# A change to a kernel

A Trainium2 kernel in Tile for eight cores. Each change is traced through the code before it is run; then its result is given, and at the end why.

## The inputs

From the reference program:

~~~python
kernel_name = 'mk_recurrent_d2_jaxref_r8_a2907b'
~~~

The reference program's inputs, by name, type and shape, before any split over the cores:

~~~text
L0_attn_inputs: bfloat16 [16, 512, 128]
L0_attn_Wq: bfloat16 [128, 128]
L0_attn_bq: bfloat16 [128]
L0_ffn_phi_w: bfloat16 [2048, 128]
L0_ffn_phi_b: bfloat16 [2048]
L0_ffn_expert_w: bfloat16 [64, 128, 128]
L0_ffn_expert_b: bfloat16 [64, 128]
L1_attn_W_in: bfloat16 [128, 128]
L1_attn_W_ig: bfloat16 [128, 128]
L1_attn_b_ig: bfloat16 [128]
L1_attn_W_rg: bfloat16 [128, 128]
L1_attn_b_rg: bfloat16 [128]
L1_attn_lam: bfloat16 [128]
L1_attn_W_out: bfloat16 [128, 128]
L1_attn_h0: bfloat16 [1, 1, 128]
L1_attn_norm_w: bfloat16 [128]
L1_ffn_W_r: bfloat16 [128, 128]
L1_ffn_W_k: bfloat16 [128, 128]
L1_ffn_W_v: bfloat16 [128, 128]
L1_ffn_mu_r: bfloat16 [128]
L1_ffn_mu_k: bfloat16 [128]
~~~

## The kernel

This version passes the check below.

~~~python
import numpy as np
import ml_dtypes
from concourse import mybir, bass
from concourse.libnrt import PhysicalAddress, get_dma_mask_from_physical, logical_to_physical_core_id
AF = mybir.ActivationFunctionType
ALU = mybir.AluOpType
AX = mybir.AxisListType
F32 = mybir.dt.float32
BF = mybir.dt.bfloat16
I32 = mybir.dt.int32
ENG = mybir.EngineType
SQD = float(1.0 / np.sqrt(np.float32(128.0)))
def input_shard_spec():
    ax = ("core_a", "core_b", "hbm")
    return {
        "L0_attn_inputs": (ax, None, None),
        "L0_ffn_expert_w": (ax, None, None),
        "L0_ffn_expert_b": (ax, None),
    }
def _table():
    k = np.arange(128)
    ident = np.eye(128)
    zd = (k[:, None] % 4 == np.arange(4)[None, :]).astype(np.float32)
    zc = (k[:, None] // 4 == np.arange(32)[None, :]).astype(np.float32)
    cent = np.eye(128) - 1.0 / 128
    avg = np.full((128, 128), 1.0 / 128)
    ones = np.ones((128, 128))
    sel = np.zeros((128, 256))
    for i in range(2):
        for m in range(128):
            sel[4 * i + m % 4, 128 * i + m] = 1.0
    return np.concatenate([ident, zd, zc, ones, cent, avg, sel], axis=1).astype(ml_dtypes.bfloat16)
def kernel(tc, ins, outs):
    nc = tc.nc
    V, S, G, T = nc.vector, nc.scalar, nc.gpsimd, nc.tensor
    out = outs[0]
    groups = [list(range(8))]
    table = nc.inline_tensor(_table(), name="ctab")
    with (
        tc.sbuf_pool(name="sb", bufs=1) as sb,
        tc.sbuf_pool(name="wk", bufs=2) as wk,
        tc.psum_pool(name="pl", bufs=2) as pl,
        tc.psum_pool(name="pt", bufs=2) as pt,
        tc.psum_pool(name="pz", bufs=2) as pz,
        tc.psum_pool(name="px", bufs=2) as px,
    ):
        with tc.manual_schedule(engines={ENG.PE, ENG.DVE, ENG.Activation, ENG.Pool}):
            wrm = sb.tile([128, 256], BF, name="wrm")
            G.memset(wrm[:], 0.0)
            xt = sb.tile([128, 8, 128], BF, name="xt")
            xv = ins["L0_attn_inputs"].rearrange("b (p t) d -> p b (t d)", t=4)
            ph = sb.tile([128, 16, 128], BF, name="ph")
            phv = ins["L0_ffn_phi_w"].rearrange("(j p) d -> p j d", p=128)
            ct = sb.tile([128, 804], BF, name="ct")
            for b, eng in enumerate((nc.sync, S)):
                eng.dma_start(out=xt[:, 4 * b:4 * b + 4, :].rearrange("p t d -> p (t d)"), in_=xv[:, b, :])
            for g in range(2):
                S.dma_start(out=ph[:, 4 * g:4 * g + 4, :], in_=phv[:, 4 * g:4 * g + 4, :])
            S.preload_act_table_set("natural_log_exp_and_others")
            nc.sync.dma_start(out=ct[:, 0:292], in_=table[:, 0:292])
            pbr = sb.tile([16, 128], BF, name="pbr")
            nc.sync.dma_start(out=pbr[:], in_=ins["L0_ffn_phi_b"].rearrange("(j p) -> j p", j=16))
            for g in range(2, 4):
                nc.sync.dma_start(out=ph[:, 4 * g:4 * g + 4, :], in_=phv[:, 4 * g:4 * g + 4, :])
            vec = sb.tile([5, 128], BF, name="vec")
            names = ("L0_attn_bq", "L1_attn_b_ig", "L1_attn_b_rg", "L1_attn_lam", "L1_attn_h0", "L1_attn_norm_w", "L1_ffn_mu_r", "L1_ffn_mu_k")
            def load_row(i, tile, row):
                src = ins[names[i]]
                src = src[0] if names[i] == "L1_attn_h0" else src[:].unsqueeze(0)
                nc.sync.dma_start(out=tile[row:row + 1, :], in_=src)
            vec3 = sb.tile([3, 128], BF, name="vec3")
            for i in range(3):
                load_row(5 + i, vec3, i)
            wst = sb.tile([128, 7, 128], BF, name="wst")
            for i, nm in enumerate(("L1_attn_W_in", "L1_attn_W_ig", "L1_attn_W_rg", "L1_attn_W_out", "L1_ffn_W_r", "L1_ffn_W_k", "L1_ffn_W_v")):
                nc.sync.dma_start(out=wst[:, i, :], in_=ins[nm][:, :])
            for i in range(5):
                load_row(i, vec, i)
            wq = sb.tile([128, 128], BF, name="wq")
            nc.sync.dma_start(out=wq[:], in_=ins["L0_attn_Wq"][:, :])
            nc.sync.dma_start(out=ct[:, 292:804], in_=table[:, 292:804])
            ew = sb.tile([128, 8, 128], BF, name="ew")
            nc.sync.dma_start(out=ew[:], in_=ins["L0_ffn_expert_w"].rearrange("n d h -> d n h"))
            eb = sb.tile([8, 128], BF, name="eb")
            nc.sync.dma_start(out=eb[:], in_=ins["L0_ffn_expert_b"][:, :])
            pbrow = sb.tile([1, 2048], BF, name="pbrow")
            nc.sync.dma_start(out=pbrow[:], in_=ins["L0_ffn_phi_b"][:].unsqueeze(0))
            ident = ct[:, 0:128]
            zdm = ct[:, 128:132]
            zcm = ct[:, 132:164]
            ones = ct[:, 164:292]
            cent = ct[:, 292:420]
            avg = ct[:, 420:548]
            sel = ct[0:8, 548:804]
            eps5 = sb.tile([128, 1], F32, name="eps5")
            G.memset(eps5[:], 1e-5)
            eps6 = sb.tile([128, 1], F32, name="eps6")
            G.memset(eps6[:], 1e-6)
            eps16 = sb.tile([128, 1], F32, name="eps16")
            G.memset(eps16[:], 16e-6)
            onep = sb.tile([128, 1], F32, name="onep")
            G.memset(onep[:], 1.0 + 1e-6)
            eps8 = sb.tile([128, 1], F32, name="eps8")
            G.memset(eps8[:], 1e-8)
            mhalf = sb.tile([128, 8], F32, name="mhalf")
            G.memset(mhalf[:], -0.5)
            identf = sb.tile([128, 128], F32, name="identf")
            ttm = sb.tile([128, 2, 516], BF, name="ttm")
            G.memset(ttm[:], 0.0)
            VV = sb.tile([128, 8, 128], BF, name="VV")
            xTs = []
            for b in range(2):
                xT = sb.tile([128, 4, 130], BF, name=f"xT{b}")
                G.memset(xT[:, :, 0:2], 0.0)
                xTs.append(xT)
            xn = sb.tile([128, 8, 128], BF, name="xn")
            mv = sb.tile([128, 8, 2], F32, name="mv")
            rstd = sb.tile([128, 8], F32, name="rstd")
            lnv = sb.tile([128, 8], F32, name="lnv")
            xnT = sb.tile([128, 1024], BF, name="xnT")
            phB = sb.tile([128, 16, 128], BF, name="phB")
            pbT = sb.tile([128, 16], F32, name="pbT")
            st0 = sb.tile([128, 8, 6], F32, name="st0")
            pbp = sb.tile([16, 32, 4], BF, name="pbp")
            wp = pl.tile([128, 256], F32, tag="l", name="wp")
            def warm(n):
                for i in range(n):
                    T.matmul(wp[:], wrm[:, 0:128], wrm[:], start=True, stop=True)
            warm(14)
            def stats(ts):
                for t in ts:
                    V.bn_stats(st0[:, t, :], xt[:, t, :])
                for t in ts:
                    V.bn_aggr(mv[:, t, :], st0[:, t, :])
            def norm(b):
                sl = slice(4 * b, 4 * b + 4)
                S.activation(lnv[:, sl], mv[:, sl, 1], AF.Ln, bias=eps5[:])
                S.activation(rstd[:, sl], lnv[:, sl], AF.Exp, scale=-0.5)
            def xnorm(b):
                for t in (4 * b + 3, 4 * b, 4 * b + 1, 4 * b + 2):
                    eng = G if t == 7 else V
                    eng.tensor_scalar(xn[:, t, :], xt[:, t, :], mv[:, t, 0:1], rstd[:, t:t + 1], ALU.subtract, ALU.mult)
            def xturn(b):
                tp = px.tile([128, 512], BF, tag="x")
                for t in range(4):
                    T.transpose(tp[:, 128 * t:128 * t + 128], xn[:, 4 * b + t, :], ident)
                V.tensor_copy(xnT[:, 512 * b:512 * b + 512], tp[:])
            def phiturn(g, eng):
                tp = pt.tile([128, 4, 128], BF, tag="t")
                for j in range(4):
                    T.transpose(tp[:, j, :], ph[:, 4 * g + j, :], ident)
                o, i_ = phB[:, 4 * g:4 * g + 4, :].rearrange("d j (p l) -> d j l p", l=4), tp[:].rearrange("d j (l p) -> d j l p", l=4)
                if eng is S:
                    S.copy(o, i_)
                else:
                    V.tensor_copy(o, i_)
            fs = sb.tile([128, 5], F32, name="fs")
            fa = sb.tile([128, 1], F32, name="fa")
            fm = sb.tile([1, 1], F32, name="fm")
            fi = sb.tile([1, 1], I32, name="fi")
            stats(range(0, 4))
            norm(0)
            phiturn(0, S)
            warm(4)
            stats(range(4, 6))
            xnorm(0)
            stats(range(6, 8))
            xturn(0)
            norm(1)
            G.tensor_copy(pbp[:], pbr[:].rearrange("j (l p) -> j p l", l=4))
            bp = pz.tile([128, 16], BF, tag="z")
            T.transpose(bp[:], pbp[:].rearrange("j p l -> j (p l)"), ident[0:16, 0:16])
            S.copy(pbT[:], bp[:])
            xnorm(1)
        EB = sb.tile([128, 16, 1024], BF, name="EB")
        XS = sb.tile([128, 8, 256], BF, name="XS")
        XR = sb.tile([128, 8, 256], BF, name="XR")
        YA = sb.tile([128, 8, 256], BF, name="YA")
        OG = [[sb.tile([128, 8, 256], BF, name=f"OG{b}{h}") for h in range(2)] for b in range(2)]
        with tc.collective(replica_groups=groups, shared_outs=[XR[:], YA[:], OG[0][0][:], OG[0][1][:], OG[1][0][:], OG[1][1][:]], sems=6) as cc:
            dds = {}
            xps_ = {}
            def logits(j, hs=(0, 1)):
                for h in hs:
                    lp = pl.tile([128, 512], F32, tag="l")
                    T.matmul(lp[:], phB[:, j, :], xnT[:, 512 * h:512 * h + 512], start=True, stop=True)
                    S.activation(EB[:, j, 512 * h:512 * h + 512], lp[:], AF.Exp, bias=pbT[:, j:j + 1])
            def turn(j, n=8, zs=(0,)):
                dds.setdefault(j, [])
                for z0 in zs:
                    tp = pt.tile([128, n, 128], BF, tag="t", name=f"tp{j}{z0}")
                    zt = pz.tile([128, 4 * n], F32, tag="z", name=f"zt{j}{z0}")
                    for z in range(n):
                        e = EB[:, j, 128 * (z0 + z):128 * (z0 + z) + 128]
                        T.transpose(tp[:, z, :], e, ident)
                        T.matmul(zt[:, 4 * z:4 * z + 4], e, zdm, start=True, stop=True)
                    rd = wk.tile([128, 4 * n], BF, tag="rd", name=f"rd{j}{z0}")
                    with nc.allow_low_precision(reason="reciprocal of the group sum, a bf16 factor"):
                        V.reciprocal(rd[:], zt[:])
                    dd = wk.tile([128, n, 128], BF, tag=f"dd{n}", name=f"dd{j}{z0}")
                    V.tensor_tensor(dd[:].rearrange("z t (p l) -> z t p l", l=4), tp[:].rearrange("z t (p l) -> z t p l", l=4),
                                    rd[:].rearrange("z (t l) -> z t l", l=4).unsqueeze(2).broadcast_to([128, n, 32, 4]), ALU.mult)
                    dds[j] += [dd[:, z, :] for z in range(n)]
            def gatherx(j):
                if j % 2 == 0:
                    xps_[0] = px.tile([128, 2, 128], F32, tag="x", name=f"xp{j}")
                dd = dds.pop(j)
                for z in range(8):
                    T.matmul(xps_[0][:, j % 2, :], xn[:, z, :], dd[z], start=(z == 0), stop=(z == 7))
                if j % 2 == 1:
                    S.copy(XS[:, j // 2, :], xps_[0][:].rearrange("d j f -> d (j f)"))
            QT = sb.tile([128, 1024], BF, name="QT")
            QN = sb.tile([128, 1024], BF, name="QN")
            vc = sb.tile([128, 9], F32, name="vc")
            def qkv(k):
                b = k // 2
                bs = slice(512 * b, 512 * b + 512)
                if k == 0:
                    vps2 = pz.tile([128, 5], BF, tag="z")
                    T.transpose(vps2[:], vec[:], ident[0:5, 0:5])
                    V.tensor_copy(vc[:, 0:5], vps2[:])
                    V.tensor_scalar(vc[:, 8:9], vps2[:, 0:1], -SQD, None, ALU.mult)
                qp = px.tile([128, 512], BF if k % 2 else F32, tag="x", name=f"qp{k}")
                if k % 2 == 0:
                    T.matmul(qp[:], wq[:], xnT[:, bs], start=True, stop=True)
                    S.activation(QT[:, bs], qp[:], AF.Identity, bias=vc[:, 0:1])
                    V.tensor_scalar(QN[:, bs], qp[:], -SQD, vc[:, 8:9], ALU.mult, ALU.add)
                else:
                    for t in range(4):
                        T.transpose(qp[:, 128 * t:128 * t + 128], QT[:, 512 * b + 128 * t:512 * b + 128 * t + 128], ident)
                    S.copy(VV[:, 4 * b:4 * b + 4, :], qp[:].rearrange("p (t d) -> p t d", t=4))
            wT = sb.tile([128, 9, 128], BF, name="wT")
            hb = sb.tile([128, 2], F32, name="hb")
            la = sb.tile([128, 1], F32, name="la")
            c4 = sb.tile([128, 1], F32, name="c4")
            omu = sb.tile([128, 2], F32, name="omu")
            def weights(k):
                if k == 0:
                    V.tensor_scalar(hb[:], vc[:, 1:3], 0.5, None, ALU.mult)
                    V.tensor_scalar(la[:], vc[:, 3:4], -80.0, None, ALU.max)
                    S.activation(la[:], la[:], AF.Exp, scale=-1.0)
                elif k == 1:
                    V.tensor_scalar(la[:], la[:], 1.0, None, ALU.add)
                    V.reciprocal(la[:], la[:])
                elif k == 2:
                    S.activation(la[:], la[:], AF.Ln, bias=eps8[:])
                else:
                    V.tensor_scalar(c4[:], la[:], 4.0, None, ALU.mult)
            wps_ = {}
            def weights2(k):
                if k == 0:
                    vps3 = pz.tile([128, 3], BF, tag="z")
                    T.transpose(vps3[:], vec3[:], ident[0:3, 0:3])
                    V.tensor_copy(vc[:, 5:8], vps3[:])
                    wps_[0] = px.tile([128, 8, 128], BF, tag="x", name="wps")
                    for i in range(7):
                        T.transpose(wps_[0][:, i, :], wst[:, i, :], ident)
                    V.tensor_scalar(omu[:], vc[:, 6:8], -1.0, 1.0, ALU.mult, ALU.add)
                    return
                wps = wps_[0]
                if k == 1:
                    V.tensor_scalar(wT[:, 0, :], wps[:, 0, :], 0.5, None, ALU.mult)
                    V.tensor_copy(wT[:, 1:3, :], wps[:, 1:3, :])
                    S.activation(wT[:, 4, :], wps[:, 4, :], AF.Copy, scale=vc[:, 6:7])
                    S.activation(wT[:, 5, :], wps[:, 4, :], AF.Copy, scale=omu[:, 0:1])
                else:
                    V.tensor_scalar(wT[:, 3, :], wps[:, 3, :], vc[:, 5:6], None, ALU.mult)
                    V.tensor_copy(wT[:, 8, :], wps[:, 6, :])
                    S.activation(wT[:, 6, :], wps[:, 5, :], AF.Copy, scale=vc[:, 7:8])
                    S.activation(wT[:, 7, :], wps[:, 5, :], AF.Copy, scale=omu[:, 1:2])
            pE = [sb.tile([128, 4, 512], BF, name=f"pE{b}") for b in range(2)]
            pT = [sb.tile([128, 4, 4, 128], BF, name=f"pT{b}") for b in range(2)]
            mxs = [sb.tile([128, 4], F32, name=f"mx{b}") for b in range(2)]
            rsum = [sb.tile([128, 4], F32, name=f"rsum{b}") for b in range(2)]
            sps = {}
            def eprob(b, i, pool, tag, now=True):
                sp = pool.tile([128, 512], F32, tag=tag, name=f"sp{b}{i}")
                T.matmul(sp[:], QN[:, 512 * b + 128 * i:512 * b + 128 * i + 128], QT[:, 512 * b:512 * b + 512], start=True, stop=True)
                sps[b, i] = sp
                if now:
                    emin(b, i)
            def emin(b, i):
                V.tensor_reduce(mxs[b][:, i:i + 1], sps[b, i][:], AX.X, ALU.min)
            def eexp(b, i):
                S.activation(pE[b][:, i, :], sps.pop((b, i))[:], AF.Exp, scale=-1.0, bias=mxs[b][:, i:i + 1], accum_out=rsum[b][:, i:i + 1])
            ets = {}
            def eturn(b, h, pool=None, tag="t"):
                tp = (pool or pt).tile([128, 2, 4, 128], BF, tag=tag, name=f"et{b}{h}")
                for i in range(2):
                    for k in range(4):
                        T.transpose(tp[:, i, k, :], pE[b][:, 2 * h + i, 128 * k:128 * k + 128], ident)
                ets[b, h] = tp
            def eturned(b, h, eng=V):
                tp = ets.pop((b, h))
                o = pT[b][:, 2 * h:2 * h + 2, :, :]
                if eng is S:
                    S.copy(o, tp[:])
                else:
                    V.tensor_copy(o, tp[:])
            def safety(q):
                if q < 4:
                    jk = wk.tile([128, 512], BF, tag="jq")
                    pq = ph[:, 4 * q:4 * q + 4, :].rearrange("p j d -> p (j d)")
                    V.scalar_tensor_tensor(jk[:], pq, 16.0, pq, ALU.mult, ALU.mult, accum_out=fs[:, q:q + 1])
                elif q == 4:
                    jk = wk.tile([128, 512], BF, tag="jq")
                    S.activation(jk[:, 0:16], pbT[:], AF.Square, accum_out=fs[:, 4:5])
                    V.tensor_copy(identf[:], ident)
                elif q == 5:
                    V.tensor_reduce(fa[:], fs[:], AX.X, ALU.add)
                elif q == 6:
                    fp = pz.tile([1, 128], F32, tag="z")
                    T.transpose(fp[:], fa[:], identf[:])
                    V.reduce_max(fm[:], fp[:], axis=AX.X)
                    V.tensor_scalar(fi[:], fm[:], 400.0, None, ALU.is_ge)
            zps = {}
            def zmm(b, ts):
                if b not in zps:
                    zps[b] = pz.tile([128, 4, 32], F32, tag="z", name=f"zp{b}")
                for t in ts:
                    for j in range(16):
                        T.matmul(zps[b][:, t, :], EB[:, j, 512 * b + 128 * t:512 * b + 128 * t + 128], zcm, start=(j == 0), stop=(j == 15))
            with tc.manual_schedule(engines={ENG.PE, ENG.DVE, ENG.Activation, ENG.Pool}):
                logits(0, (0,))
                logits(1, (0,))
                xturn(1)
                logits(0, (1,))
                logits(1, (1,))
                for j in range(16):
                    if j < 15:
                        turn(j)
                    else:
                        turn(15, 4, (0, 4))
                    if j < 3:
                        phiturn(j + 1, V)
                    if 13 <= j < 15:
                        eexp(0, j - 13)
                    if j + 2 < 16:
                        logits(j + 2)
                    if j >= 1:
                        gatherx(j - 1)
                    if j < 3:
                        weights2(j)
                    if 3 <= j < 10:
                        safety(j - 3)
                    if 8 <= j < 12:
                        qkv(j - 8)
                    if 9 <= j < 13:
                        weights(j - 9)
                    if j == 12:
                        eprob(0, 0, px, "x")
                    elif j == 13:
                        eprob(0, 1, pz, "z")
                eprob(0, 2, pl, "l", now=False)
                eprob(0, 3, pl, "l", now=False)
                gatherx(15)
                eprob(1, 0, px, "x", now=False)
                emin(0, 2)
                eexp(0, 2)
                emin(0, 3)
                zmm(0, (0,))
                eprob(1, 1, pz, "z", now=False)
                zmm(0, (1, 2, 3))
            rv = nc.values_load(fi[:], min_val=0, max_val=1)
            with tc.If(rv):
                lg = wk.tile([128, 2048], F32, tag="lg", bufs=1)
                ls = wk.tile([128, 2048], F32, tag="ls", bufs=1)
                cb = wk.tile([128, 2048], BF, tag="cb", bufs=1)
                xs = wk.tile([128, 2048], F32, tag="xs", bufs=1)
                V.memset(xs[:], 0.0)
                full = lambda a: a[:].rearrange("z (j p l) -> z j p l", j=16, l=4)
                with tc.For_i(0, 1024, 128) as t0:
                    for q in range(4):
                        lp = pl.tile([128, 512], F32, tag="l")
                        T.matmul(lp[:], xnT[:, bass.ds(t0, 128)], phB[:, 4 * q:4 * q + 4, :], start=True, stop=False)
                        T.matmul(lp[:].rearrange("z (j p l) -> z j p l", j=4, l=4), ones[0:1, :],
                                 pbrow[:, 512 * q:512 * q + 512].rearrange("o (j l p) -> o j p l", j=4, l=4), start=False, stop=True)
                        V.tensor_copy(lg[:, 512 * q:512 * q + 512], lp[:])
                    for d in range(2):
                        if d == 0:
                            red = lambda a: a[:].rearrange("z (j p l) -> z j l p", j=16, l=4)
                            n, sh = 64, lambda a: a[:].rearrange("z (j l) -> z j l", l=4).unsqueeze(2).broadcast_to([128, 16, 32, 4])
                            ax = AX.X
                        else:
                            red = lambda a: a[:].rearrange("z (j p l) -> z p j l", j=16, l=4)
                            n, sh = 32, lambda a: a[:].unsqueeze(1).unsqueeze(3).broadcast_to([128, 16, 32, 4])
                            ax = AX.XY
                        m = wk.tile([128, n], F32, tag=f"fm{d}", bufs=1)
                        mo = m[:] if d else m[:].rearrange("z (j l) -> z j l", l=4)
                        V.tensor_reduce(mo, red(lg), ax, ALU.max)
                        V.tensor_tensor(full(ls), full(lg), sh(m), ALU.subtract)
                        S.activation(ls[:], ls[:], AF.Exp)
                        V.tensor_reduce(mo, red(ls), ax, ALU.add)
                        V.reciprocal(m[:], m[:])
                        V.tensor_tensor(full(cb), full(ls), sh(m), ALU.mult)
                        if d == 0:
                            for q in range(4):
                                xq = px.tile([128, 512], F32, tag="x")
                                T.matmul(xq[:], xn[:].rearrange("p t d -> p (t d)")[:, bass.ds(t0, 128)], cb[:, 512 * q:512 * q + 512], start=True, stop=True)
                                V.tensor_tensor(xs[:, 512 * q:512 * q + 512], xs[:, 512 * q:512 * q + 512], xq[:], ALU.add)
                        else:
                            for h in range(2):
                                tp = pt.tile([128, 8, 128], BF, tag="t")
                                for j in range(8):
                                    T.transpose(tp[:, j, :], cb[:, 1024 * h + 128 * j:1024 * h + 128 * j + 128], ident)
                                V.tensor_copy(EB[:, 8 * h:8 * h + 8, bass.ds(t0, 128)], tp[:])
                G.tensor_copy(XS[:].rearrange("d r f -> d (r f)"), xs[:])
                V.memset(zps[0][:], 1.0)
            inc = cc.remote_dma_broadcast_einops(XR[:], XS[:], remote_sem=cc.sems[0], rearrange="R p S f -> S p R f")
            cc.wait_inc(cc.sems[0], inc, acquire=[XR[:]])
            RC = sb.tile([128, 1024], BF, name="RC")
            tdm = sb.tile([128, 1], F32, name="tdm")
            ysb = sb.tile([128, 256], BF, name="ysb")
            def combine(b):
                rcb = wk.tile([128, 4, 32], BF, tag="rcb")
                zf = zps[b][:].rearrange("z t p -> z (t p)")
                if b == 0:
                    rcf = wk.tile([128, 128], F32, tag="rcf")
                    S.activation(rcf[:], zf, AF.Ln)
                    S.activation(rcb[:].rearrange("z t p -> z (t p)"), rcf[:], AF.Exp, scale=-1.0)
                else:
                    with nc.allow_low_precision(reason="reciprocal of the expert sum, a bf16 factor"):
                        V.reciprocal(rcb[:].rearrange("z t p -> z (t p)"), zf)
                return rcb
            rcxs = {}
            def rcexp(b, rcb):
                rcxs[b] = wk.tile([128, 4, 32, 4], BF, tag="rcx", name=f"rcx{b}")
                (V if b else G).tensor_copy(rcxs[b][:], rcb[:].unsqueeze(3).broadcast_to([128, 4, 32, 4]))
            def rcturn(b):
                rp = pt.tile([128, 512], BF, tag="t")
                for t in range(4):
                    T.transpose(rp[:, 128 * t:128 * t + 128], rcxs[b][:, t].rearrange("z p l -> z (p l)"), ident)
                if b:
                    S.copy(RC[:, 512 * b:512 * b + 512], rp[:])
                else:
                    V.tensor_copy(RC[:, 512 * b:512 * b + 512], rp[:])
            def cmul(b, js, eng):
                for j in js:
                    o = EB[:, j:j + 2, 512 * b:512 * b + 512]
                    eng.tensor_tensor(o, o, RC[:, 512 * b:512 * b + 512].unsqueeze(1).broadcast_to([128, 2, 512]), ALU.mult)
            sat = sb.tile([128, 8, 128], BF, name="sat")
            ops_ = {}
            def rsumr(b):
                V.tensor_scalar(rsum[b][:], rsum[b][:], 2.0, None, ALU.mult)
                V.reciprocal(rsum[b][:], rsum[b][:])
            def attend(b, h):
                if b == 0:
                    op = pt.tile([128, 2, 128], F32, tag="t")
                elif h == 0:
                    ops_[2] = pz.tile([128, 4, 128], F32, tag="z", name="op1")
                if b:
                    op = ops_[2][:, 2 * h:2 * h + 2, :]
                else:
                    op = op[:]
                for g in range(2):
                    for k in range(4):
                        T.matmul(op[:, g, :], pT[b][:, 2 * h + g, k, :], VV[:, 4 * b + k, :], start=(k == 0), stop=(k == 3))
                ops_[b, h] = op
            def sates(b, h):
                op = ops_.pop((b, h))
                for g in range(2):
                    c = 2 * h + g
                    S.activation(sat[:, 4 * b + c, :], op[:, g, :], AF.Copy, scale=rsum[b][:, c:c + 1])
            winT, wigT, wrgT, woutT, wrA, wrB, wkA, wkB, wvT = (wT[:, i, :] for i in range(9))
            def expert():
                yield
                xc = sb.tile([128, 256], BF, name="xc")
                xps = px.tile([128, 256], F32, tag="x")
                for r in range(8):
                    T.matmul(xps[:], ident, XR[:, r, :], start=(r == 0), stop=(r == 7))
                V.tensor_scalar(xc[:], xps[:], -33000.0, 65000.0, ALU.max, ALU.min)
                yield
                cps = px.tile([128, 256], F32, tag="x")
                T.matmul(cps[:], cent, xc[:], start=True, stop=True)
                xsq = sb.tile([128, 256], BF, name="xsq")
                S.activation(xsq[:], cps[:], AF.Square)
                yield
                vps = pz.tile([128, 256], F32, tag="z")
                T.matmul(vps[:], avg, xsq[:], start=True, stop=True)
                lnx = sb.tile([128, 256], F32, name="lnx")
                S.activation(lnx[:], vps[:], AF.Ln, bias=eps5[:])
                S.activation(lnx[:], lnx[:], AF.Exp, scale=-0.5)
                S.activation(tdm[:], lnx[:, 0:1], AF.Tanh)
                yield
                xh = sb.tile([128, 256], F32, name="xh")
                V.tensor_tensor(xh[:], cps[:], lnx[:], ALU.mult)
                yield
                S.activation(ttm[:].rearrange("d i (l c) -> d i l c", c=129)[:, :, :, 0:128:4],
                             xh[:].rearrange("d (i p l) -> d i l p", i=2, l=4), AF.Tanh)
                yield
                yps = px.tile([128, 256], F32, tag="x")
                for i in range(2):
                    T.matmul(yps[:, 128 * i:128 * i + 128], sel[:, 128 * i:128 * i + 128], eb[:], start=(i == 0), stop=False, skip_group_check=True)
                for i in range(2):
                    for l in range(4):
                        T.matmul(yps[:, 128 * i:128 * i + 128], ttm[:, i, 128 * l:128 * l + 128], ew[:, 4 * i + l, :], start=False, stop=(l == 3), skip_group_check=True)
                V.tensor_copy(ysb[:], yps[:])
                inc = cc.remote_dma_broadcast_einops(YA[:], ysb[:], remote_sem=cc.sems[1], repeat="R p f -> S p R f")
                cc.wait_inc(cc.sems[1], inc, acquire=[YA[:]])
            with tc.manual_schedule(engines={ENG.PE, ENG.DVE, ENG.Activation, ENG.Pool}):
                ex = expert()
                eexp(0, 3)
                emin(1, 0)
                eexp(1, 0)
                eprob(1, 2, px, "x", now=False)
                eprob(1, 3, pl, "l", now=False)
                r0 = combine(0)
                rcexp(0, r0)
                emin(1, 1)
                eexp(1, 1)
                emin(1, 2)
                eexp(1, 2)
                emin(1, 3)
                eexp(1, 3)
                next(ex)
                next(ex)
                rcturn(0)
                cmul(0, (12, 14, 10), G)
                zmm(1, (0,))
                next(ex)
                eturn(0, 0)
                eturned(0, 0)
                next(ex)
                eturn(0, 1)
                cmul(0, (0, 2), V)
                next(ex)
                zmm(1, (1, 2, 3))
                r1 = combine(1)
                rsumr(0)
                rsumr(1)
                eturn(1, 0)
                eturn(1, 1, px, "x")
                next(ex)
                eturned(0, 1, S)
                eturned(1, 0, S)
                rcexp(1, r1)
                for _ in ex:
                    pass
                rcturn(1)
                attend(0, 0)
                sates(0, 0)
                cmul(0, (4, 6, 8), V)
                attend(0, 1)
                eturned(1, 1, S)
                attend(1, 0)
                sates(0, 1)
                sates(1, 0)
                cmul(1, (10, 12, 14), G)
                cmul(1, (0, 2, 4, 6, 8), V)
            x1 = sb.tile([128, 8, 128], BF, name="x1")
            x2 = [sb.tile([128, 512], BF, name=f"x2{b}") for b in range(2)]
            mv1 = sb.tile([128, 8, 2], F32, name="mv1")
            ve1 = sb.tile([128, 8], F32, name="ve1")
            rs1 = sb.tile([128, 8], F32, name="rs1")
            st_ = [dict() for _ in range(2)]
            yps_ = {}
            xns_ = {}
            sgs_ = {}
            def ymm(b, ts, js=range(16)):
                for t in ts:
                    if t % 2 == 0 and js[0] == 0:
                        yps_[b, t // 2] = (px if b else pl).tile([128, 2, 128], F32, tag="x" if b else "l", name=f"yp{b}{t}")
                    yp = yps_[b, t // 2]
                    for j in js:
                        tt0 = 512 * b + 128 * t
                        T.matmul(yp[:, t % 2, :], EB[:, j, tt0:tt0 + 128], YA[:, j // 2, 128 * (j % 2):128 * (j % 2) + 128], start=(j == 0), stop=(j == 15))
            def ygate(b, h):
                yp = yps_[b, h]
                th = wk.tile([128, 2, 128], BF, tag="th")
                S.activation(th[:], yp[:], AF.Tanh, scale=0.5)
                sg = wk.tile([128, 2, 128], BF, tag="sg")
                V.scalar_tensor_tensor(sg[:], th[:], 1.0, yp[:], ALU.add, ALU.mult)
                sgs_[b, h] = sg
            def yadd(b, h, between=lambda: None):
                sl = slice(4 * b + 2 * h, 4 * b + 2 * h + 2)
                sg = sgs_.pop((b, h))
                V.tensor_tensor(sg[:], sg[:], sat[:, sl, :], ALU.mult)
                between()
                V.tensor_tensor(x1[:, sl, :], sg[:], xt[:, sl, :], ALU.add)
            def ystat(b, h, between=lambda: None):
                ts = range(4 * b, 4 * b + 4) if h is None else range(4 * b + 2 * h, 4 * b + 2 * h + 2)
                sl = slice(ts[0], ts[-1] + 1)
                for t in ts:
                    V.bn_stats(st0[:, t, :], x1[:, t, :])
                between()
                for t in ts:
                    V.bn_aggr(mv1[:, t, :], st0[:, t, :])
                V.tensor_scalar(ve1[:, sl], mv1[:, sl, 1], 1e-5, None, ALU.add)
                G.tensor_tensor(rs1[:, sl], ve1[:, sl], mhalf[:, sl], ALU.pow)
            def ynorm(b, h):
                xn1 = wk.tile([128, 2, 128], BF, tag="xn1", name=f"xn1{b}{h}")
                for k in range(2):
                    t = 4 * b + 2 * h + k
                    V.tensor_scalar(xn1[:, k, :], x1[:, t, :], mv1[:, t, 0:1], rs1[:, t:t + 1], ALU.subtract, ALU.mult)
                xns_[b, h] = xn1
            def yturn(b, h):
                tp = pt.tile([128, 2, 128], BF, tag="t")
                for k in range(2):
                    T.transpose(tp[:, k, :], xns_[b, h][:, k, :], ident)
                V.tensor_copy(xTs[b][:, 2 * h:2 * h + 2, 2:130], tp[:])
            nat = "p (q t) -> p t q"
            def gate_mm(b, order, between=lambda: None):
                xT = xTs[b]
                cur = [xT[:, t, 2:130] for t in range(4)]
                prv = [xT[:, 3, 1:129], cur[0], cur[1], cur[2]]
                spec = dict(gr=(pl, "l", wrgT, None), kp=(px, "x", wkA, wkB), gi=(pt, "t", wigT, None), rp=(pl, "l", wrA, wrB), gp=(pz, "z", winT, None))
                for n in order:
                    pool, tag, wa, wb = spec[n]
                    ps = pool.tile([128, 512], F32, tag=tag, name=f"{n}{b}")
                    for t in range(4):
                        o = ps[:, 128 * t:128 * t + 128]
                        for k, (w, x) in enumerate(((wa, cur[t]), (wb, prv[t]))):
                            if w is not None:
                                l, r = (x, w) if n == "rp" else (w, x)
                                T.matmul(o, l, r, start=(k == 0), stop=(k == 1 or wb is None))
                    st_[b][n] = ps
                    if n == "kp":
                        between()
            def new(b, n, dt=BF):
                st_[b][n] = wk.tile([128, 512], dt, tag=n, name=f"{n}{b}")
                return st_[b][n][:]
            def g_thr(b):
                S.activation(st_[b]["gr"][:], st_[b]["gr"][:], AF.Tanh, scale=0.5, bias=hb[:, 1:2])
            def g_kr(b, eng):
                if eng is S:
                    S.activation(new(b, "kr"), st_[b]["kp"][:], AF.Relu)
                else:
                    V.tensor_scalar(new(b, "kr"), st_[b]["kp"][:], 0.0, None, ALU.max)
            def g_ka(b):
                kr = st_[b]["kr"][:]
                V.tensor_tensor(kr, kr, kr, ALU.mult)
            def g_a2(b):
                aa = st_[b]["aa"][:]
                G.tensor_tensor(new(b, "a2", F32), aa, aa, ALU.mult)
            def g_thi(b):
                S.activation(new(b, "thi"), st_[b]["gi"][:], AF.Tanh, scale=0.5, bias=hb[:, 0:1])
            def g_thf(b):
                S.activation(new(b, "thf"), st_[b]["rp"][:], AF.Tanh, scale=0.5)
            def g_ix(b):
                V.scalar_tensor_tensor(new(b, "ix").rearrange(nat, t=4), st_[b]["thi"][:].rearrange("p (t q) -> p t q", t=4), 1.0,
                                       st_[b]["gp"][:].rearrange("p (t q) -> p t q", t=4), ALU.add, ALU.mult)
            def g_vp(b):
                vp = pz.tile([128, 512], F32, tag="z", name=f"vp{b}")
                for t in range(4):
                    T.matmul(vp[:, 128 * t:128 * t + 128], st_[b]["kr"][:, 128 * t:128 * t + 128], wvT, start=True, stop=True)
                st_[b]["vp"] = vp
            def g_aa(b):
                S.activation(new(b, "aa", F32).rearrange(nat, t=4), st_[b]["gr"][:].rearrange("p (t q) -> p t q", t=4), AF.Exp, scale=c4[:], bias=c4[:])
            def g_ff(b):
                V.scalar_tensor_tensor(new(b, "ff"), st_[b]["thf"][:], 1.0, st_[b]["vp"][:], ALU.add, ALU.mult)
            def g_thg(b):
                S.activation(new(b, "thg"), st_[b]["ff"][:], AF.Tanh, scale=0.25)
            def g_g2p(b):
                d = st_[b]
                G.tensor_tensor(new(b, "g2f", F32), d["thg"][:], d["ff"][:], ALU.mult)
                G.tensor_tensor(new(b, "g2"), d["g2f"][:], d["ff"][:], ALU.add)
            def root(b):
                d = st_[b]
                S.activation(new(b, "uu"), d["a2"][:], AF.Sqrt, scale=-1.0, bias=onep[:])
            def recur(b, part=None):
                d = st_[b]
                if part != 1:
                    hh, hsq = d["hh"], d["hsq"]
                    vs = pt.tile([128, 4], F32, tag="t", name=f"vs{b}")
                    for t in range(4):
                        T.matmul(vs[:, t:t + 1], hsq[:, t:512:4], avg[:, 0:1], start=True, stop=True)
                    sp = [px.tile([128, 256], F32, tag="x", name=f"so{b}{h}") for h in range(2)]
                    for t in range(4):
                        T.matmul(sp[t // 2][:, 128 * (t % 2):128 * (t % 2) + 128], hh[:, t:512:4], woutT, start=True, stop=True)
                    d.update(sp=sp, vs=vs)
                if part != 0:
                    vs = d["vs"]
                    rl = wk.tile([128, 4], F32, tag="rl", name=f"rl{b}")
                    rr = wk.tile([128, 4], F32, tag="rr", name=f"rr{b}")
                    if b:
                        S.activation(rl[:], vs[:], AF.Sqrt, scale=16.0, bias=eps16[:])
                        V.reciprocal(rr[:], rl[:])
                    else:
                        V.tensor_scalar(rl[:], vs[:], 16.0, 16e-6, ALU.mult, ALU.add)
                        G.tensor_tensor(rr[:], rl[:], mhalf[:, 0:4], ALU.pow)
                    d.update(rr=rr)
            def finish(b, h, before_add=lambda: None):
                d = st_[b]
                g2, sp, rr = d["g2"], d["sp"], d["rr"]
                c = slice(256 * h, 256 * h + 256)
                for t in (2 * h, 2 * h + 1):
                    k = slice(128 * t, 128 * t + 128)
                    sk = sp[h][:, 128 * (t % 2):128 * (t % 2) + 128]
                    if h:
                        S.activation(d["hsq"][:, k], sk, AF.Copy, scale=rr[:, t:t + 1])
                    else:
                        V.scalar_tensor_tensor(g2[:, k], sk, rr[:, t:t + 1], g2[:, k], ALU.mult, ALU.mult)
                if h:
                    V.tensor_tensor(g2[:, c], g2[:, c], d["hsq"][:, c], ALU.mult)
                before_add()
                V.tensor_tensor(x2[b][:, c], g2[:, c], x1[:, 4 * b + 2 * h:4 * b + 2 * h + 2, :].rearrange("p t d -> p (t d)"), ALU.add)
            def gather():
                parts = [(b, h) for b in range(2) for h in range(2)]
                for arm in tc.SwitchCoreId([ENG.Pool, ENG.SP], n=256):
                    me = arm.logical % 8
                    base = (arm.logical - me) % 128
                    phys = [logical_to_physical_core_id(base + r, arm.node_id_4, trn_type="TRN2") for r in range(8)]
                    if me:
                        pa = PhysicalAddress.from_phys(phys[0], node_id=arm.node_id_4)
                        for b, h in parts:
                            cc.remote_dma(OG[b][h][:, me, :], x2[b][:, 256 * h:256 * h + 256], remote_sem=cc.sems[2 + 2 * b + h], pid=pa.pnc, routing_id=pa.rid,
                                          dma_engine_mask=get_dma_mask_from_physical(phys[me], phys[0]))
                    else:
                        tot = sum(get_dma_mask_from_physical(phys[r], phys[0]).bit_count() for r in range(1, 8))
                        ov = out.rearrange("(r b) (p t) d -> b p r (t d)", b=2, t=4)
                        for b in range(2):
                            G.dma_start(out=ov[b, :, 0, :], in_=x2[b][:])
                        for b, h in parts:
                            cc.wait_inc(cc.sems[2 + 2 * b + h], tot, acquire=[OG[b][h][:]])
                            nc.sync.dma_start(out=ov[b, :, 1:8, 256 * h:256 * h + 256], in_=OG[b][h][:, 1:8, :])
            with tc.manual_schedule(engines={ENG.PE, ENG.DVE, ENG.Activation, ENG.Pool}):
                ymm(0, (0, 1))
                ygate(0, 0)
                yadd(0, 0)
                ystat(0, 0)
                ymm(0, (2, 3))
                ygate(0, 1)
                attend(1, 1)
                sates(1, 1)
                yadd(0, 1)
                ystat(0, 1)
                ynorm(0, 0)
                ymm(1, (0, 1, 2))
                ynorm(0, 1)
                ygate(1, 0)
                yturn(0, 0)
                yturn(0, 1)
                ymm(1, (3,), range(0, 8))
                gate_mm(0, ("gr",))
                ymm(1, (3,), range(8, 16))
                g_thr(0)
                gate_mm(0, ("gi", "rp", "gp", "kp"))
                yadd(1, 0)
                ystat(1, 0)
                ygate(1, 1)
                g_aa(0)
                g_a2(0)
                yadd(1, 1)
                ystat(1, 1)
                g_thi(0)
                g_thf(0)
                S.preload_act_table_set("sqrt_and_others")
                kw = px.tile([128, 256], F32, tag="x", name="kw")
                def keep(n):
                    for i in range(n):
                        T.matmul(kw[:], wrm[:, 0:128], wrm[:], start=True, stop=True)
                keep(10)
                ynorm(1, 0)
                yturn(1, 0)
                keep(6)
                root(0)
                ynorm(1, 1)
                g_kr(0, V)
                yturn(1, 1)
                g_ka(0)
                g_ix(0)
                gate_mm(1, ("gr",))
                g_vp(0)
                gate_mm(1, ("kp", "rp", "gi", "gp"))
                g_ff(0)
                d0 = st_[0]
                V.tensor_tensor(d0["ix"][:], d0["ix"][:], d0["uu"][:], ALU.mult)
                hh0 = new(0, "hh")
                S.activation(tdm[:], d0["uu"][:, 511:512], AF.Tanh)
                g_thr(1)
                g_kr(1, S)
                g_ka(1)
                V.tensor_tensor_scan(hh0, d0["aa"][:], d0["ix"][:], vc[:, 4:5], ALU.mult, ALU.add)
                g_vp(1)
                g_thf(1)
                g_aa(1)
                g_a2(1)
                g_thi(1)
                g_thg(0)
                g_ff(1)
                V.tensor_tensor(new(0, "hsq"), hh0, hh0, ALU.mult)
                recur(0, 0)
                g_thg(1)
                recur(0, 1)
                S.preload_act_table_set("sqrt_and_others")
                g_ix(1)
                V.scalar_tensor_tensor(new(0, "g2"), d0["thg"][:], 1.0, d0["ff"][:], ALU.add, ALU.mult)
                g_g2p(1)
                root(1)
                d1 = st_[1]
                finish(0, 0, lambda: V.tensor_tensor(d1["ix"][:], d1["ix"][:], d1["uu"][:], ALU.mult))
                V.tensor_tensor_scan(new(1, "hh"), d1["aa"][:], d1["ix"][:], vc[:, 4:5], ALU.mult, ALU.add)
                V.tensor_tensor(new(1, "hsq"), st_[1]["hh"][:], st_[1]["hh"][:], ALU.mult)
                finish(0, 1)
                recur(1)
                finish(1, 0)
                finish(1, 1)
            gather()
~~~

## The check

Each version is built for the chip and then run in the instruction-level simulator with its race detector on. The run must end, and the outputs must be finite and agree with the reference within bounds. A version can fail by a data race, a semaphore race, a deadlock, NaN or inf, wrong values, a read of memory that it has not written, or a refusal by the build. The simulator fills memory that was never written with NaN and refuses most reads of bytes that still belong to an earlier tile. Tile gives a tile its slot at its first write; tiles of one tag take their slots in the order in which the code first writes them, while other ready work may be reordered; a deadlock over slots is found when the kernel is built. The race detector takes semaphore waits and drains, with what follows from them, as order. Queue order serves between TensorE's matmuls and transposes, except in the row-tile case below; on another engine it does not order a compute instruction's write after an earlier compute instruction's read, whatever the distance. It also counts as data races, when nothing orders them, two engines on one PSUM bank and 32-partition quadrant, reads included; two matmuls from different row tiles of one tiling mode into one bank and quadrant; and two Pool instructions in which different Q7 cores both read or both write the same 16 partitions, the cores being counted from each operand's start partition. A wait on an engine's compute instruction covers its earlier compute instructions. Most reads of SBUF or PSUM bytes last written under another tensor's name are refused, padding included.

## Change 1, to the kernel above

~~~diff
--- before.py
+++ after.py
@@ -352,8 +352,8 @@
                     elif j == 13:
                         eprob(0, 1, pz, "z")
                 eprob(0, 2, pl, "l", now=False)
+                gatherx(15)
                 eprob(0, 3, pl, "l", now=False)
-                gatherx(15)
                 eprob(1, 0, px, "x", now=False)
                 emin(0, 2)
                 eexp(0, 2)
@@ -361,6 +361,8 @@
                 zmm(0, (0,))
                 eprob(1, 1, pz, "z", now=False)
                 zmm(0, (1, 2, 3))
+                eexp(0, 3)
+                eprob(1, 2, pl, "l", now=False)
             rv = nc.values_load(fi[:], min_val=0, max_val=1)
             with tc.If(rv):
                 lg = wk.tile([128, 2048], F32, tag="lg", bufs=1)
@@ -499,10 +501,8 @@
                 cc.wait_inc(cc.sems[1], inc, acquire=[YA[:]])
             with tc.manual_schedule(engines={ENG.PE, ENG.DVE, ENG.Activation, ENG.Pool}):
                 ex = expert()
-                eexp(0, 3)
                 emin(1, 0)
                 eexp(1, 0)
-                eprob(1, 2, px, "x", now=False)
                 eprob(1, 3, pl, "l", now=False)
                 r0 = combine(0)
                 rcexp(0, r0)
@@ -511,13 +511,13 @@
                 emin(1, 2)
                 eexp(1, 2)
                 emin(1, 3)
-                eexp(1, 3)
                 next(ex)
                 next(ex)
                 rcturn(0)
                 cmul(0, (12, 14, 10), G)
                 zmm(1, (0,))
                 next(ex)
+                eexp(1, 3)
                 eturn(0, 0)
                 eturned(0, 0)
                 next(ex)
~~~

### Trace

1. Hunks in order.
   - Hunk 1 swaps `gatherx(15)` and `eprob(0, 3, pl, "l", now=False)` on the PE. It touches the px tile `xp14`, XS and a pl bank.
   - Hunk 2 adds `eexp(0, 3)` and `eprob(1, 2, pl, "l", now=False)` before the `tc.If`. It touches pE[0][:,3], rsum[0][:,3], and a pl slot in place of a px slot.
   - Hunk 3 deletes the old `eexp(0, 3)` and the old `eprob(1, 2, px, "x", now=False)`.
   - Hunk 4 moves `eexp(1, 3)` on ACT from before the first two `next(ex)` to after the third.

2. Hunk 1: does `gatherx(15)` find its operands earlier? `dds[15]` is filled by `turn(15, 4, (0, 4))`, four slices twice, so 8 entries. `xps_[0]` was made by `gatherx(14)` in trip j=15. The PE writes the half `j % 2` = 1, and `S.copy(XS[:, 7, :], ...)` drains the tile. Nothing here uses sp03. sp03's slot comes from the second half of logits(15), read by its Exp in trip 13. That closes the swap.

3. pl slots (two) around hunk 2. logits(15) uses both; sp02 takes one, sp03 the other. Does sp12 get a slot at its first write? `emin(0, 2)` and `eexp(0, 2)` precede it in the code and are the only readers of sp02, so that slot is released. The matmul waits for the ACT read, and ACT's queue before that read holds only the XS copy and earlier work. No cycle arises. sp12 sits in sp02's bank and sp03's bank is released by the new `eexp(0, 3)`.

4. Is `eexp(0, 3)` fed? It needs mxs[0][:,3], written by `emin(0, 3)` a few lines earlier on DVE; the dependency is tracked by Tile and becomes a semaphore wait. The same chain separates the DVE and ACT reads of sp03's bank, the second waiting for the first. The `sps.pop` of (0,3) occurs once, because hunk 3 removes the other call.

5. The If block: do its tiles still find slots?
   - Live across it before: sp03 in pl, sp10 in px, zps[0] and sp11 in pz.
   - Live across it now: sp12 in pl, sp10 in px, zps[0] and sp11 in pz.
   - So the four `lp` per trip share one pl slot, as they had to with sp03 live: q=0 is written by two matmuls, copied by `V.tensor_copy(lg...)`, then q=1 follows, up to q=3. `xq` has the px slot besides sp10.
   
   The count is unchanged. The block rewrites EB, XS and zps[0], none of which sp12 or pE[0] uses. QN and QT for batch 1 were written by `qkv(2)` in trip 10, and are not altered in the block.

6. After the If: `eprob(1, 3, pl, "l")` takes the pl slot of sp03/lp, which is free. Its old path also needed one free pl slot. sp12 and sp13 now hold both pl slots until `eexp(1, 2)` and `eexp(1, 3)`. Is any "l" tile first written before those? combine, rcturn, zmm(1), attend and expert use pt, pz and px; the next "l" is `ymm(0, (0, 1))` in the last schedule. It comes after both, so there is no slot deadlock.

7. px slots without sp12: sp10 is freed by `eexp(1, 0)`. Then xps (freed by the xc clamp), cps (freed by `xh` at the fifth `next`), `et11` and yps. et11 and yps are written after the fifth next, so both slots serve. This is looser than before.

8. Hunk 4: does anyone read pE[1][:,3] or rsum[1][:,3] too early? The third `next(ex)` emits cps and the Square. Then comes `eexp(1, 3)`. `rsumr(1)` and `eturn(1, 1)`, which reads rows 2 and 3, come after `r1 = combine(1)`, later in the code. mxs[1][:,3] is from `emin(1, 3)`, still earlier. Closed for order of values.

9. Can hunk 4 close a wait cycle? ACT's Square now precedes `eexp(1, 3)` and waits for cps, hence xc, hence XR from all cores. XR's send needs only XS, finished before. The PE's cps matmul and `zmm(1, (0,))` need no slot held by sp13: zps[1] takes one of the pz slots freed by `combine(0)`'s Ln and `eexp(1, 1)`. No cycle. The tables: Square, Exp, Ln, Exp alternate where Exp already followed; the Trainium skill on ScalarE says the compiler puts a load before every activation that needs one, so values hold.

10. Weighing: the riskiest new access is sp12 in pl across the If. `eexp(0, 2)` frees its bank and `eexp(0, 3)` leaves the other for `lp`. No missing writer, wait or slot was found. The forecast is a pass, with residual doubt on slot choice inside the control-flow block.

Verdict before the run: it passes the check (chance of passing: 90 in 100).

### Result

The version deadlocked.

~~~text
concourse.bass_interp.DeadlockException: Deadlock detected!
Tile lp_1091 (needed by I-1073, BassTileConditionalBlock from kernel.py::367) is waiting for a slot of tag 'l' of pool 'pl' (bufs=2); only 1 of that tag's slots is held (by sp12_1056), but this control-flow block can't start until as many are free as its body uses.
If the tiles on a line above must be live at the same time, raise bufs= for their tag or give some of them another tag.
Core 0, ins I-1155, InstRemoteDMABroadcastHostgenTriggerAnt from kernel.py::411 deadlocked waiting for instruction I-1153, InstTensorCopy from kernel.py::409 to complete in instruction I-1155
Core 0, ins I-1156, InstRemoteWaitInc from kernel.py::412 deadlocked waiting for instruction I-1155, InstRemoteDMABroadcastHostgenTriggerAnt from kernel.py::411 to complete in instruction I-1156
Core 0, ins I-1166, InstMatmult from kernel.py::278 deadlocked waiting for instruction I-1104, InstMatmult from kernel.py::377 to start in instruction I-1166
Core 0, ins I-1169, InstActivation from kernel.py::421 deadlocked waiting for instruction I-1154, InstMemset from kernel.py::410 to complete in instruction I-1169
Core 0, ins I-1170, InstActivation from kernel.py::422 deadlocked waiting for instruction I-1169, InstActivation from kernel.py::421 to complete in instruction I-1170
Core 0, ins I-1172, InstTensorCopy from kernel.py::430 deadlocked waiting for instruction I-1170, InstActivation from kernel.py::422 to complete in instruction I-1172
Core 0, ins I-1174, InstActivation from kernel.py::285 deadlocked waiting for instruction I-1170, InstActivation from kernel.py::422 to start in instruction I-1174
Core 0, ins I-1176, InstActivation from kernel.py::285 deadlocked waiting for instruction I-1174, InstActivation from kernel.py::285 to start in instruction I-1176
Core 0, ins I-1177, InstTensorReduce from kernel.py::283 deadlocked waiting for instruction I-1166, InstMatmult from kernel.py::278 to complete in instruction I-1177
[cut]
~~~

## Trying a fix

The message says the conditional block cannot start while sp12 holds one of the two 'l' slots: its body has four lp and needs both. Change 1's early `eprob(1, 2, pl, "l", now=False)` sets this off. sp12 is freed by `eexp(1, 2)`, which sits on ACT behind `combine(0)`'s Ln (I-1169). That Ln waits for the block's `V.memset(zps[0][:], 1.0)` (I-1154), so the wait is a circle. The old sp03 and sp10 had readers ahead of that Ln, which likely ran before the block. A repair can allocate sp12 after the block, or free it without the Ln. Moving the eprob after the block, still in pl, relies on no reordering and leaves `combine(0)` alone. sp10 and px are unchanged; sp11 and zps[0] are in pz, which the block does not allocate. The list is cut.

~~~diff
--- before.py
+++ after.py
@@ -363,5 +363,4 @@
                 zmm(0, (1, 2, 3))
                 eexp(0, 3)
-                eprob(1, 2, pl, "l", now=False)
             rv = nc.values_load(fi[:], min_val=0, max_val=1)
             with tc.If(rv):
@@ -504,4 +503,5 @@
                 emin(1, 0)
                 eexp(1, 0)
+                eprob(1, 2, pl, "l", now=False)
                 eprob(1, 3, pl, "l", now=False)
                 r0 = combine(0)
~~~

sp02 and sp03 are both released by Exps before the If, so lp can have both slots. Afterwards sp12 and sp13 take the two, and no further 'l' tile is written until ymm, after `eexp(1, 3)`. The px block need rests on `eexp(1, 0)`, still ahead of the Ln, as before. The remaining risk is the later `eexp(1, 3)` behind the Square; its readers follow it in the code, so a pass is likely. Chance of passing: 91 in 100.

The patched version passed the check.

The run confirms that with sp12 written after the block the build orders all instructions and the check passes; it was not run on a chip. The patch cures the fault and gives up only the early place of `eprob(1, 2)`; its move to pl stays. "relies on no reordering" holds for pl alone: in px, sp10 is still live at the `tc.If`, and its reader `eexp(1, 0)` has to be ordered ahead of the block.

## Why change 1 failed

The rule comes from the message: a control-flow block starts only when as many slots of a tag are free as its body uses. A tile that holds one of those slots and that the body itself does not use may be live at the `tc.If` in the code only if its last reader can be ordered ahead of the block; zps[0], in pz, is not bound by this, since the body writes zps[0] itself and allocates no new pz tile. Before the change sp03 was such a tile: `eexp(0, 3)` stood first in the next ACT sequence and needed nothing from the block.

On a chip. The build stops while the instructions are being ordered, so no program exists and nothing reaches a chip.

The trace in hindsight. Step 5 failed: "So the four `lp` per trip share one pl slot, as they had to with sp03 live". It assumed that the block can run with one slot and that sp03 must stay live; neither was tested. Its equal live count is no evidence, because sp03 and sp12 differ in when their readers can run: in the code `eexp(0, 3)` precedes `r0 = combine(0)`, and `eexp(1, 2)` follows it.

Step 5's "`xq` has the px slot besides sp10" is wrong in the same way: by the message's rule the four `xq` per trip need both px slots free.

Step 6 is right about the "l" tiles written later, but its "no slot deadlock" looks only after the block. Step 9's "No cycle" examined only the moved `eexp(1, 3)`. Its "XR's send needs only XS, finished before" passes over the block's own write of XS: in the message the send I-1155 waits for that copy, I-1153. Step 10 took its pass from these steps, and its "`eexp(0, 3)` leaves the other for `lp`" repeats the error of step 5, since one free slot does not let the block start.

To carry over. When a tile is left live across a `tc.If` whose body uses the same tag, count how many slots of the tag must be free for the body. If the tile holds one of them, its last reader must not wait, through its engine's queue or a dependency, for anything that depends on the block.
